# A change to a kernel

A Trainium2 kernel in raw Bass. Each change is traced through the code before it is run; then its result is given, and at the end why.

## The inputs

From the reference program:

~~~python
kernel_name = 'mk_prb_d1_jaxref_r8_8197c9'
_drawn_inputs = setup_inputs
def setup_inputs(seed: int=0):
    np.random.seed(seed)
    _w = jnp.asarray
    def _L0_attn_setup():
        import jax, jax.numpy as jnp
        import numpy as np
        D_MODEL = 256
        H = 16
        D_K = D_MODEL // H
        key = jax.random.key(seed)
        ks = jax.random.split(key, 9)
        b, n, d = (2, 256, D_MODEL)
        s = 1.0 / np.sqrt(d)
        return {'x': jax.random.normal(ks[0], (b, n, d), jnp.float32), 'Wq': jax.random.normal(ks[1], (d, d), jnp.float32) * s, 'bq': jax.random.normal(ks[2], (d,), jnp.float32) * 0.01, 'Wk': jax.random.normal(ks[3], (d, d), jnp.float32) * s, 'bk': jax.random.normal(ks[4], (d,), jnp.float32) * 0.01, 'Wv': jax.random.normal(ks[5], (d, d), jnp.float32) * s, 'bv': jax.random.normal(ks[6], (d,), jnp.float32) * 0.01, 'Wo': jax.random.normal(ks[7], (d, d), jnp.float32) * s, 'bo': jax.random.normal(ks[8], (d,), jnp.float32) * 0.01}
    _L0_attn_in = _L0_attn_setup()
    def _L0_ffn_setup():
        import jax, jax.numpy as jnp
        import numpy as np
        H = 256
        E = 16
        K = 4
        I = 176
        IS = 176 * 2
        B, S = (1, 128)
        key = jax.random.key(seed)
        ks = jax.random.split(key, 9)
        scale = 0.02
        return {'hidden_states': jax.random.normal(ks[0], (B, S, H), dtype=jnp.float32), 'gate_w': jax.random.normal(ks[1], (E, H), dtype=jnp.float32) * scale, 'w_gate': jax.random.normal(ks[2], (E, H, I), dtype=jnp.float32) * scale, 'w_up': jax.random.normal(ks[3], (E, H, I), dtype=jnp.float32) * scale, 'w_down': jax.random.normal(ks[4], (E, I, H), dtype=jnp.float32) * scale, 'sw_gate': jax.random.normal(ks[5], (H, IS), dtype=jnp.float32) * scale, 'sw_up': jax.random.normal(ks[6], (H, IS), dtype=jnp.float32) * scale, 'sw_down': jax.random.normal(ks[7], (IS, H), dtype=jnp.float32) * scale}
    _L0_ffn_in = _L0_ffn_setup()
    _d = {'L0_attn_x': _L0_attn_in['x'], 'L0_attn_Wq': _L0_attn_in['Wq'], 'L0_attn_bq': _L0_attn_in['bq'], 'L0_attn_Wk': _L0_attn_in['Wk'], 'L0_attn_bk': _L0_attn_in['bk'], 'L0_attn_Wv': _L0_attn_in['Wv'], 'L0_attn_bv': _L0_attn_in['bv'], 'L0_attn_Wo': _L0_attn_in['Wo'], 'L0_attn_bo': _L0_attn_in['bo'], 'L0_ffn_gate_w': _L0_ffn_in['gate_w'], 'L0_ffn_w_gate': _L0_ffn_in['w_gate'], 'L0_ffn_w_up': _L0_ffn_in['w_up'], 'L0_ffn_w_down': _L0_ffn_in['w_down'], 'L0_ffn_sw_gate': _L0_ffn_in['sw_gate'], 'L0_ffn_sw_up': _L0_ffn_in['sw_up'], 'L0_ffn_sw_down': _L0_ffn_in['sw_down']}
    _x0 = _d['L0_attn_x']
    _d['L0_attn_x'] = jax.random.normal(jax.random.fold_in(jax.random.key(seed), 1), (4, 1024, 256), dtype=_x0.dtype)
    del _x0
    return _d
def setup_inputs(seed=0):
    import zlib
    import numpy as np
    out = dict(_drawn_inputs(seed))
    spreads = {}
    factors = {'L0_attn_bq': 64.0,
     'L0_attn_bk': 64.0,
     'L0_attn_bv': 36.409,
     'L0_attn_bo': 39.848,
     'L0_ffn_gate_w': 8.0,
     'L0_ffn_w_gate': 8.0,
     'L0_ffn_w_up': 8.0,
     'L0_ffn_w_down': 7.998,
     'L0_ffn_sw_gate': 2.907,
     'L0_ffn_sw_up': 2.878,
     'L0_ffn_sw_down': 2.875,
     'L0_attn_Wq': 3.5,
     'L0_attn_Wk': 3.512,
     'L0_attn_Wv': 2.761}
    for name, (base, spread) in spreads.items():
        noise = np.random.default_rng([zlib.crc32(name.encode()), seed]).standard_normal(out[name].shape)
        drawn = base * np.exp(spread * noise) if base else spread * noise
        out[name] = jnp.asarray(drawn.astype(out[name].dtype))
    for name, factor in factors.items():
        out[name] = (out[name] * factor).astype(out[name].dtype)
    return out
~~~

## The kernel

This version passes the check below. Parts that the changes do not touch are left out, as marked.

~~~python
from contextlib import ExitStack
import concourse.bass as bass
from concourse import mybir
F32 = mybir.dt.float32
F16 = mybir.dt.float16
BF16 = mybir.dt.bfloat16
I32 = mybir.dt.int32
U32 = mybir.dt.uint32
ALU = mybir.AluOpType
ACT = mybir.ActivationFunctionType
AX = mybir.AxisListType
P = 128
XS = 64.0
WS = 256.0
# ... lines 15 to 23 left out
def token_mixer_with_experts(nc, x, wq, bq, wk, bk, wv, bv, wo, bo,
                             gate_w, w_gate, w_up, w_down, sw_gate, sw_up, sw_down, out):
    B, N, D = x.shape
    T = B * N
    E, _, I = w_gate.shape
    SH = sw_gate.shape[1] // I
    EW = E + SH
    H, DK = 16, D // 16
    TOPK = 4
    HC = D // P
    IP = I // 2
    TT = T // P
    CH = 512
    NCH = T // CH
    TPC = CH // P
    HG = H // 4
    NG = B * HG
    KT = N // P
    QC = N // CH
    UT = T * TOPK // P + E
# ... lines 44 to 59 left out
    with keep:
        def alloc(ctx):
            def sb(name, shape, dt=F32):
                return ctx.enter_context(nc.sbuf_tensor(name, shape, dt))
            def ps(name, shape, dt=F32):
                return ctx.enter_context(nc.psum_tensor(name, shape, dt))
            def sem(name):
                return ctx.enter_context(nc.semaphore(name))
            return sb, ps, sem
        sb, _, sem = alloc(keep)
        ident16 = sb("ident16", [P, P], F16)
        idh = sb("idh", [P, 2, P], BF16)
        ident = sb("ident", [P, P])
        gu_w = sb("gu_w", [P, EW, 2, HC, 2 * I], F16)
        dn_w = sb("dn_w", [IP, EW, 2, 2, D], F16)
# ... lines 75 to 84 left out
        qk_in = [sem(f"qk_in{i}") for i in range(NB)]
        v_in = [sem(f"v_in{i}") for i in range(NB)]
        s = Kernel()
        s.x, s.wq, s.bq, s.wk, s.bk, s.wv, s.bv, s.wo = x, wq, bq, wk, bk, wv, bv, wo
        s.bo, s.gate_w, s.w_gate, s.w_up, s.w_down, s.sw_gate, s.sw_up, s.sw_down = bo, gate_w, w_gate, w_up, w_down, sw_gate, sw_up, sw_down
        s.xf, s.out, s.xrow_d, s.xcol_d, s.q_d, s.k_d, s.v_d, s.slot_d = xf, out, xrow_d, xcol_d, q_d, k_d, v_d, slot_d
        s.rsum_d, s.alloc, s.ident16, s.idh, s.ident, s.gu_w, s.dn_w, s.woP = rsum_d, alloc, ident16, idh, ident, gu_w, dn_w, woP
        s.maskq, s.keepk, s.logits, s.entry, s.slot_i, s.tile_e, s.B, s.N = maskq, keepk, logits, entry, slot_i, tile_e, B, N
# ... lines 93 to 99 stand in the diff
        attention_and_experts(nc, s)
class Kernel:
# ... lines 102 to 114 left out
def prepare(nc, s):
    D, E, HC, H, DK, TT, TPC, CH, NCH = s.D, s.E, s.HC, s.H, s.DK, s.TT, s.TPC, s.CH, s.NCH
    I, IP, HG, SH = s.I, s.IP, s.HG, s.SH
    MO = D // P
    assert SH == 2 and NCH % 2 == 0 and NCH >= 6 and s.QC == 2 and s.HG == 2 * MO
    with ExitStack() as ctx:
        sb, ps, sem = s.alloc(ctx)
# ... lines 122 to 124 left out
        gT32 = sb("gT32", [P, HC, E])
        g16 = sb("g16", [P, 2, HC, E], F16)
        bqk = sb("bqk", [P, 2, MO])
        bvb = sb("bvb", [P, D])
        gu = sb("gu_stage", [P, SH, HC, 2, I])
        dn = sb("dn_stage", [IP, SH, 2, D])
        X = sb("X", [P, 2, TPC, D])
        XN = sb("XN", [P, TPC, D])
        XR = sb("XR", [P, 2, TPC, 2, D], F16)
        XT = sb("XT", [P, 2, TPC, 2, HC, P], F16)
        st6 = sb("st6", [P, TPC, 6])
        mv = sb("mv", [P, TPC, 2])
        rv = sb("rv", [P, TPC])
        re_ = sb("re_", [P, TPC])
# ... lines 139 to 144 stand in the diff
        Vg = V[:, :, :].rearrange("p (g j h) e -> p g j h e", g=HG, j=TPC)
        tp = [ps(f"tp{i}", [P, 2, 4 * P], F16) for i in range(2)]
        qk = [ps(f"qk{i}", [P, CH]) for i in range(2)]
        vp = [ps(f"vp{i}", [P, 2, D]) for i in range(2)]
        lg = ps("lg", [P, TPC, E])
        gt = ps("gt", [P, HC, E])
        const_set = sem("const_set"); const_made = sem("const_made"); wo_clear = sem("wo_clear"); wo_in = sem("wo_in")
        gu_in = [sem(f"gu_in{i}") for i in range(SH)]; hi_made = sem("hi_made"); lo_made = sem("lo_made")
        w_in = sem("w_in"); w_scaled = sem("w_scaled"); b_in = sem("b_in"); w_hi = sem("w_hi"); w_lo = sem("w_lo"); v_ones = sem("v_ones"); k_ones = sem("k_ones"); half_made = sem("half_made"); b_scaled = sem("b_scaled")
# ... lines 154 to 160 stand in the diff
        xr_st = [sem("xr_st0"), sem("xr_st1")]; xt_st = [sem("xt_st0"), sem("xt_st1")]; qk_st = [sem(f"qk_st{i}") for i in range(4)]; v_st = sem("v_st")
        block = ctx.enter_context(nc.Block())
# ... lines 163 to 165 left out
            return t.rearrange("p o c n -> p (o c) n")
        def expert_parts(e):
# ... lines 168 to 173 stand in the diff
        def _(sp):
            for i, w in enumerate((s.wq, s.wk, s.wv)):
                sp.dma_start(w32[:, i], w.rearrange("(c p) n -> p c n", p=P)).then_inc(w_in, 16)
            sp.dma_start(g32[:, :], s.gate_w).then_inc(b_in, 16)
            for i, b in enumerate((s.bq, s.bk)):
# ... lines 179 to 183 left out
            sp.dma_start(bvb[:, :], s.bv.rearrange("(a n) -> a n", a=1).broadcast_to([P, D])).then_inc(b_in, 16)
# ... lines 185 to 190 left out
            def store_rows(c):
                sp.wait_ge(xlo, TPC * (c + 1))
                sp.dma_start(s.xrow_d[c * CH:(c + 1) * CH, :].rearrange("(j p) d -> p j d", p=P),
                             XR[:, c % 2].rearrange("p j a d -> p j (a d)")).then_inc(xr_st[c % 2], 16)
            def step(c):
# ... lines 196 to 215 left out
            for p in range(2):
                sp.wait_ge(xr_st[p], 8 * NCH)
                sp.wait_ge(xt_st[p], 8 * NCH)
            for i in range(4):
                sp.wait_ge(qk_st[i], 16 * NCH)
            sp.wait_ge(v_st, 16 * NCH)
        @block.gpsimd
        def _(pool):
            def load_x(c):
                if c >= 2:
# ... lines 226 to 235 stand in the diff
                pool.memset(t[:, :], 0.0)
            for t in (s.idh, s.maskq):
                pool.memset(t[:, :, :], 0.0)
            last = pool.memset(s.keepk[:, :], 3.0e38)
            last.then_inc(const_set, 1)
            pool.wait_ge(const_set, 1)
            for t in (s.ident16, s.ident):
# ... lines 243 to 251 stand in the diff
                pool.memset(s.Vs[:, b, s.KT * s.VW:], 0.0)
            pool.wait_ge(const_made, 1)
            def halves(t, compare, fill, sign):
                for e in range(2):
                    part = t[64 * e:64 * e + 64]
                    pool.affine_select(out=part, in_=part, compare_op=compare, fill=fill, base=0,
# ... lines 258 to 262 left out
            halves(s.idh, ALU.not_equal, 1.0, 1)
            halves(s.maskq, ALU.is_ge, MASKED, 1)
# ... lines 265 to 281 stand in the diff
        @block.scalar
        def _(act):
            def root(c):
                act.wait_ge(rv_done, c + 1)
                act.activation(rstd[:, :], rv[:, :], ACT.Sqrt, scale=XS * XS).then_inc(rstd_done, 1)
            def rows_high(c):
                for j in range(TPC):
                    act.wait_ge(xn_done, TPC * c + j + 1)
                    if j == 0 and c >= 2:
                        act.wait_ge(xr_st[c % 2], 16 * (c // 2))
                    act.activation(XR[:, c % 2, j, 0], XN[:, j], ACT.Copy).then_inc(xhi, 1)
            def columns(c):
                for j in range(TPC):
                    if j % 2 == 0:
                        act.wait_ge(turned, TPC * c + j + 2)
                    if j == 0 and c >= 2:
                        act.wait_ge(xt_st[c % 2], 16 * (c // 2))
# ... lines 299 to 309 stand in the diff
                    act.wait_ge(f2_done, 4 * c + i - 1)
                bias = bqk[:, i // 2, i % MO:i % MO + 1]
                act.activation(F[:, i % 2], qk[i % 2][:, :], ACT.Identity, scale=QS / (XS * WS), bias=bias)
                if c:
                    act.wait_ge(qk_st[i], 16 * c)
# ... lines 315 to 323 stand in the diff
                               scale=1.0 / (XS * WS)).then_inc(lg_out, 1)
# ... lines 325 to 336 stand in the diff
                    to = F[:, i, h * D:(h + 1) * D].rearrange("p (g e r j) -> p e g r j", g=HG, e=2, j=2)
                    of = w32[:, i, h].rearrange("p (g j e r) -> p e g r j", g=HG, e=2, j=2)
                    for e in range(2):
                        act.activation(to[:, e], of[:, e], ACT.Copy, scale=WS).then_inc(w_scaled, 1)
            for i in range(2):
# ... lines 342 to 363 stand in the diff
                    dve.bn_stats(st6[:, j], X[:, c % 2, j]).then_inc(stats, 1)
                if c:
                    dve.wait_ge(xn_done, TPC * c)
                for j in range(TPC):
                    dve.wait_ge(stats, TPC * c + j + 1)
                    dve.bn_aggr(mv[:, j], st6[:, j]).then_inc(aggr, 1)
                dve.wait_ge(aggr, TPC * (c + 1))
                dve.tensor_scalar(re_[:, :], mv[:, :, 1], LN_EPS, None, ALU.add).then_inc(ve_done, 1)
# ... lines 372 to 382 stand in the diff
                    dve.tensor_scalar(XN[:, j], X[:, c % 2, j], mv[:, j, 0:1], rfin[:, j:j + 1],
                                      ALU.subtract, ALU.mult).then_inc(xn_done, 1)
            def rows_low(c):
                for j in range(TPC):
                    dve.wait_ge(xhi, TPC * c + j + 1)
                    dve.tensor_tensor(XR[:, c % 2, j, 1], XN[:, j], XR[:, c % 2, j, 0], ALU.subtract).then_inc(xlo, 1)
            def low_half(c, i):
                dve.wait_ge(f1_done, 4 * c + i + 1)
                dve.tensor_tensor(F2[:, i, 1], F[:, i % 2], F2[:, i, 0], ALU.subtract).then_inc(f2_done, 1)
            def values(c, i):
# ... lines 393 to 395 left out
                for g in range(HG):
                    gc = slice(4 * g * DK, 4 * (g + 1) * DK)
                    dve.scalar_tensor_tensor(
                        out=Vg[:, g, 2 * i:2 * i + 2, :, 0:DK],
# ... lines 400 to 433 stand in the diff
                dve.tensor_tensor(flat(w16[:, i, 1]), F[:, i], flat(w16[:, i, 0]), ALU.subtract).then_inc(w_lo, 1)
# ... lines 435 to 451 stand in the diff
        @block.tensor
        def _(pe):
            def turn(c):
                for j in range(TPC):
                    pe.wait_ge(xlo, TPC * c + j + 1)
                    if j == 0 and c:
                        pe.wait_ge(xt_done, TPC * c)
                    for a in range(2):
                        for h in range(HC):
                            o = (a * HC + h) * P
# ... lines 462 to 464 left out
            def step(c):
                p = c % 2
                pe.wait_ge(xt_done, TPC * (c + 1))
                for i in range(4):
# ... lines 469 to 472 left out
                    for a, b in PASSES:
                        for h in range(HC):
# ... lines 475 to 478 left out
                if later(c, 1) is not None:
# ... lines 480 to 485 stand in the diff
                        x = pe.matmul(lg[:, j], XT[:, p, j, a, h], g16[:, b, h], start=n == 0,
                                      stop=n == len(terms) - 1)
                x.then_inc(lg_done, 1)
                for i in range(2):
                    if c:
                        pe.wait_ge(v_out, 2 * HG * c)
                    for j in range(2):
                        n = 0
                        for a, b in PASSES:
                            for h in range(HC):
# ... lines 496 to 499 left out
            pe.wait_ge(const_made, 1)
            turn(0)
            pe.wait_ge(b_in, 16 * (2 * HG + 2))
# ... lines 503 to 509 stand in the diff
    TT, E, TOPK, UT, RS = s.TT, s.E, s.TOPK, s.UT, s.RS
    with ExitStack() as ctx:
        sb, ps, sem = s.alloc(ctx)
# ... lines 513 to 536 left out
        base = sb("base", [P, E])
# ... lines 538 to 555 left out
        const = sem("r_const"); step = sem("r_step"); expd = sem("r_exp"); mm = sem("r_mm")
        routed = sem("routed"); zeroed = sem("zeroed"); c0 = sem("r_c0")
# ... lines 558 to 561 left out
        def _(pool):
# ... lines 563 to 580 left out
        def _(sp):
# ... lines 582 to 585 left out
        def _(act):
# ... lines 587 to 589 left out
        def _(pe):
# ... lines 591 to 599 left out
        def _(dve):
            done = [0]
            def then(ins):
                done[0] += 1
                ins.then_inc(step, 1)
                dve.wait_ge(step, done[0])
# ... lines 606 to 664 left out
def attention_and_experts(nc, s):
    D, N, B, H, DK, HG, NG, KT, QC, CH, TT = s.D, s.N, s.B, s.H, s.DK, s.HG, s.NG, s.KT, s.QC, s.CH, s.TT
    STK, STM, VW = s.STK, s.STM, s.VW
    E, SH, I, IP, HC, UT, TOPK, T = s.E, s.SH, s.I, s.IP, s.HC, s.UT, s.TOPK, s.T
    Qs, Ks, Vs, qk_in, v_in = s.Qs, s.Ks, s.Vs, s.qk_in, s.v_in
    assert N == 2 * CH and HG == 4 and QC == 2
    with ExitStack() as ctx:
        sb, ps, sem = s.alloc(ctx)
        PB = 3
        probs = sb("probs", [P, PB, 4 * CH])
        part = sb("part", [P, 2, 2, 2, 2, KT])
# ... lines 676 to 682 left out
        YA = sb("YA", [P, KT, D])
        slots = sb("slots", [P, UT, 2], I32)
        GB, AHEAD = 8, 10
        XG = sb("XG", [P, GB, 2, HC, P], F16)
# ... lines 687 to 701 left out
        outs = ps("outs", [P, 2, D])
        mxp = smp[0:4 * KT, 0, 0:P]
        xp = turn[:, 0:2 * P].bitcast(F16)
        hp = turn[0:IP, 2 * P:4 * P]
        yp = outs[:, 0]
# ... lines 707 to 719 stand in the diff
        NV = TT * SH + UT
# ... lines 721 to 735 left out
        DIAG = [st for st, (q, t, _) in enumerate(STEPS) if t * P >= q * CH]
        SCP = []
        for st, (_, _, q0) in enumerate(STEPS):
            SCP += [(st, (0, 1))] if CH - q0 <= CH // 2 else [(st, (0,)), (st, (1,))]
        assert len(SCP) == SLOTS and MP == TURN
        LAST = [max(n for n, x in enumerate(SCP) if x[0] == st) for st in range(NST)]
        def values_at(n):
# ... lines 743 to 751 stand in the diff
            k = g % HG * SLOTS + n - PROJECT_FROM
# ... lines 753 to 763 left out
        def spread_units():
# ... lines 765 to 770 left out
            first, second, i, used = {}, {}, 0, 0
# ... lines 772 to 791 left out
        def adds_before_half(b, h):
            k = half_after(b, h)
            return 1 + k // 2 + 1 + sum(1 for x in HALF_AFTER if x < k)
        ALL_ADDS = (1 + UT // 2 + len(HALF_AFTER), UT // 2)
        a_const = sem("a_const")
        smax_done = sem("smax_done"); red_done = sem("red_done"); rmax_done = sem("rmax_done")
        mT_done = sem("mT_done"); nm_a = sem("nm_a"); nm_done = sem("nm_done"); nm_in = sem("nm_in")
        st_done = sem("st_done"); exp_done = sem("exp_done"); pv_done = sem("pv_done"); oe_done = sem("oe_done")
        sums_in = sem("sums_in"); rec_done = sem("rec_done"); rec_st = sem("rec_st"); rb_in = sem("rb_in")
        ot_done = sem("ot_done"); wo_done = sem("wo_done"); ya_done = sem("ya_done")
        scattered = sem("scattered"); sl_in = sem("sl_in")
        xg_in = [sem(f"xg_in{i}") for i in range(GB)]
# ... lines 804 to 810 stand in the diff
        out_st = [sem(f"out_st{i}") for i in range(YB)]
        block = ctx.enter_context(nc.Block())
        @block.gpsimd
        def _(pool):
            pool.memset(part[:, :, 1], -3.0e38).then_inc(a_const, 1)
            pool.memset(YA[:, 0], 0.0).then_inc(a_const, 1)
# ... lines 817 to 820 left out
            pool.dma_start(s.out[T:T + P, :], YA[:, 0]).then_inc(added[0], 16)
# ... lines 822 to 834 left out
            def scatter_add(r):
                pool.wait_ge(yo_done, ST + r + 1)
                if adds_before(r):
                    pool.wait_ge(added[r % 2], 16 * adds_before(r))
                pool.indirect_dma_start((s.out, s.acc_d)[r % 2], bass.IndirectOffsetOnAxis(ap=slots[:, r, 0:1], axis=0),
                                        Y[:, r % YB], None, compute_op=ALU.add).then_inc(added[r % 2], 16)
            def add_attention(b, h, adds):
                t0 = h * KT // 2
                pool.wait_ge(ya_done, b * KT + t0 + KT // 2)
                pool.wait_ge(added[0], 16 * adds)
# ... lines 845 to 851 stand in the diff
                pool.wait_ge(out_st[i], 16 * ST // YB)
            pool.wait_ge(cleared, 32)
# ... lines 854 to 863 left out
            for c in range(2):
                pool.wait_ge(added[c], 16 * ALL_ADDS[c])
            for b in range(B):
                pool.dma_start(s.out[b * N:(b + 1) * N, :], s.acc_d[b * N:(b + 1) * N, :],
                               accum_op=ALU.add, max_dma_last_dim=8192).then_inc(merged, 16)
# ... lines 869 to 871 left out
            pool.wait_ge(added[0], 16 * (ALL_ADDS[0] + 2))
        @block.sync
        def _(sp):
# ... lines 875 to 887 left out
            def spread_reciprocals(g):
                sp.wait_ge(rec_done, g + 1)
                sp.dma_start(s.rsum_d[g % 2].rearrange("h (p c) -> (h p) c", p=32), recs[:, :]).then_inc(rec_st, 16)
                sp.wait_ge(rec_st, 16 * (g + 1))
# ... lines 892 to 906 stand in the diff
                sp.dma_start(XC[:, t % 2].rearrange("p a c t -> p (a c t)"), s.xcol_d[t]).then_inc(xc_in[t % 2], 16)
            def late_columns(t):
                sp.wait_ge(xp_done, UT - GB + t - ST + 1)
                sp.dma_start(XG[:, t - ST].rearrange("p a c t -> p (a c t)"), s.xcol_d[t]).then_inc(late_in[t - ST], 16)
# ... lines 911 to 923 left out
            def after_second(v):
                if 0 < v <= SU and (v - 1) % SH == SH - 1:
                    t = (v - 1) // SH
# ... lines 927 to 930 left out
            sp.dma_start(s.acc_d.rearrange("(t p) d -> p t d", p=P),
                         YA[:, 0:1].broadcast_to([P, TT + 1, D])).then_inc(cleared, 16)
            sp.dma_start(s.out[ST * P:T, :], s.xf[ST * P:T, :]).then_inc(cleared, 16)
# ... lines 934 to 940 stand in the diff
                    if n == 0 and g + 2 < NG:
                        if g:
                            sp.wait_ge(st_done, SLOTS * g)
# ... lines 944 to 954 left out
                    if (g, n) in FIRST:
# ... lines 956 to 964 stand in the diff
        @block.tensor
        def _(pe):
            def masks(banks, col, mask, halves):
                for a, begin, end in halves:
                    for e in range(2):
                        rows = slice(64 * e, 64 * e + 64)
# ... lines 971 to 992 left out
            def turn_max(g):
                pe.wait_ge(rmax_done, g + 1)
                pe.transpose(mxp, rmax[:, g % 2, :], s.ident[:, :]).then_inc(mT_done, 1)
            def score_piece(g, n):
# ... lines 997 to 1002 left out
                if SLOTS * g + n:
                    pe.wait_ge(exp_done, SLOTS * g + n)
# ... lines 1005 to 1011 left out
            def values(g, st):
# ... lines 1013 to 1021 left out
                else:
                    pe.wait_ge(exp_done, SLOTS * g + LAST[st] + 1)
# ... lines 1024 to 1068 left out
            def load_expert(r):
                experts[r] = pe.value_load(s.tile_e[0:1, r:r + 1], min_val=0, max_val=E - 1)
            def expert_of(v):
                return experts[v - SU] if shared_of(v) is None else E + v % SH
            def gate_up(v):
# ... lines 1074 to 1076 left out
                if u is not None:
                    x = u // SH
                    if u % SH == 0:
# ... lines 1080 to 1082 left out
                            pe.wait_ge(late_in[x - ST], 16)
                    columns = XC[:, x % 2] if x < ST else XG[:, x - ST]
# ... lines 1085 to 1092 stand in the diff
                for a, b in PASSES:
                    for h in range(HC):
                        last = pe.matmul(gup[:, 0:2 * I], columns[:, a, h], weights_of(s.gu_w, e, b, h, slice(0, 2 * I)),
# ... lines 1096 to 1175 left out
        def _(dve):
# ... lines 1177 to 1187 left out
            def send_to_rows(g):
# ... lines 1189 to 1192 left out
                dve.scalar_tensor_tensor(out=nm[:, p, 1], in0=mxp, scalar=-1.0 / ONES, in1=nm[:, p, 0], op0=ALU.mult,
                                         op1=ALU.subtract).then_inc(nm_done, 1)
# ... lines 1195 to 1204 left out
            def normalise(g):
                b, hg = g // HG, g % HG
                dve.wait_ge(rb_in, 64 * (g + 1))
                if hg == 0 and b:
                    dve.wait_ge(wo_done, KT * b)
                for q in range(QC):
                    dve.tensor_tensor(OT[:, hg, q * CH:(q + 1) * CH], rb[:, q], oe[:, q], ALU.mult).then_inc(ot_done, 1)
# ... lines 1212 to 1217 left out
            def normalise_last(q):
                dve.wait_ge(spread, q + 1)
                dve.wait_ge(oe_done, QC * (NG - 1) + q + 1)
                dve.tensor_tensor(OT[:, HG - 1, q * CH:(q + 1) * CH], smp[:, q, :], oe[:, q], ALU.mult).then_inc(ot_done, 1)
            def silu_times_up(v):
                dve.wait_ge(th_done, v + 1)
                dve.scalar_tensor_tensor(out=sg[:, :], in0=th[:, :], scalar=1.0, in1=gup[:, 0:I],
                                         op0=ALU.add, op1=ALU.mult).then_inc(sg_done, 1)
# ... lines 1226 to 1228 left out
                dve.scalar_tensor_tensor(out=hf[:, v % FB], in0=sg[:, :], scalar=0.5 * HS / (XS * WS) ** 2,
                                         in1=gup[:, I:2 * I], op0=ALU.mult, op1=ALU.mult).then_inc(hf_done, 1)
            def low_part(v):
                dve.wait_ge(hh_done, v + 1)
                dve.tensor_tensor(h16[:, v % 2, 1].rearrange("i c t -> i (c t)"), hp,
                                  h16[:, v % 2, 0].rearrange("i c t -> i (c t)"), ALU.subtract).then_inc(hl_done, 1)
            def shared_out(t):
                if t >= ST:
                    dve.wait_ge(y_done, SH * (t + 1) + UT)
                    if (t - ST) % (KT // 2) == 0:
                        dve.wait_ge(added[0], 16 * (adds_before_half(B - 2, (t - ST) // (KT // 2)) + 1))
                    dve.tensor_scalar(YA[:, t - ST], yp, 1.0 / (HS * WS), None, ALU.mult).then_inc(yo_done, 1)
                    return
                dve.wait_ge(y_done, SH * (t + 1))
# ... lines 1243 to 1245 left out
                dve.scalar_tensor_tensor(out=Y[:, t % YB], in0=yp, scalar=1.0 / (HS * WS), in1=xs[:, t % 2],
                                         op0=ALU.mult, op1=ALU.add).then_inc(yo_done, 1)
            def attention_out(b, t):
                dve.wait_ge(wo_done, b * KT + t + 1)
                if b == B - 1:
                    with_shared(t, early)
                    return
# ... lines 1253 to 1259 stand in the diff
                dve.tensor_tensor(YA[:, t], bank, YA[:, t], ALU.add).then_inc(ya_done, 1)
            def mask_probs(g, st):
                w = CH - STEPS[st][2]
                block = probs[:, st % PB, 0:4 * w].rearrange("p (h w) -> p h w", h=4)[:, :, 0:P]
# ... lines 1264 to 1275 stand in the diff
                    shared_out(u // SH)
            dve.wait_ge(a_const, 1)
# ... lines 1278 to 1281 left out
            for g in range(NG):
                for n in range(SLOTS):
                    a, z = FIRST.get((g, n)), SECOND.get((g, n))
                    if a is not None and z is not None:
# ... lines 1286 to 1293 left out
                    if project_at(g, n) is not None:
# ... lines 1295 to 1298 left out
                    if a is not None:
                        silu_times_up(a)
# ... lines 1301 to 1309 stand in the diff
                        normalise(g - 1)
                    if n == OUT0:
# ... lines 1312 to 1326 left out
        def _(act):
            def exps(g, n):
                st, pairs = SCP[n]
                w = CH - STEPS[st][2]
                act.wait_ge(st_done, SLOTS * g + n + 1)
# ... lines 1332 to 1334 left out
                if len(pairs) == 2:
                    to = probs[:, st % PB, 0:4 * w].rearrange("p (j e w) -> p e j w", j=2, e=2)
                    of = stp[:, :, 0:2 * w].rearrange("p e (j w) -> p e j w", j=2)
                else:
                    j = pairs[0]
# ... lines 1340 to 1351 stand in the diff
                    act.wait_ge(sg_done, v)
                act.activation(th[:, :], gup[:, 0:I], ACT.Tanh, scale=0.5 / (XS * WS)).then_inc(th_done, 1)
            def high_part(v):
# ... lines 1355 to 1357 left out
                act.activation(h16[:, v % 2, 0].rearrange("i c t -> i (c t)"), hp, ACT.Copy).then_inc(hh_done, 1)
            def columns(r):
                act.wait_ge(xp_done, r + 1)
                act.wait_ge(gu_done, SU + r - 1)
                act.activation(XC[:, r % 2].rearrange("p a c t -> p (a c t)"), xp, ACT.Copy).then_inc(xc_done, 1)
# ... lines 1363 to 1366 left out
            def routed_out(r):
# ... lines 1368 to 1372 left out
                else:
                    act.wait_ge(added[r % 2], 16 * (adds_before(r - YB) + 1))
                weight = slots[:, :, :].bitcast(F32)[:, r, 1:2]
                act.activation(Y[:, r % YB], yp, ACT.Copy, scale=weight).then_inc(yo_done, 1)
            for g in range(NG):
                for n in range(SLOTS):
                    a, z = FIRST.get((g, n)), SECOND.get((g, n))
                    if a is not None and z is not None:
                        second_half(z)
                    exps(g, n)
                    if a is not None:
                        if SU <= a + 1 < SU + UT:
                            columns(a + 1 - SU)
# ... lines 1386 to 1394 stand in the diff
def kernel(**inputs):
# ... lines 1396 to 1411 left out
~~~

## The check

Each version is built for the chip and then run in the instruction-level simulator with its race detector on. The run must end, and the outputs must be finite and agree with the reference within bounds. A version can fail by a data race, a semaphore race, a deadlock, NaN or inf, wrong values, a read of memory that it has not written, or a refusal by the build. The simulator fills memory that was never written with NaN and refuses most reads of bytes that still belong to an earlier tile.

## Change 1, to the kernel above

~~~diff
--- before.py
+++ after.py
@@ -93,7 +93,6 @@
         s.D, s.T, s.E, s.I, s.SH, s.EW, s.H, s.DK = D, T, E, I, SH, EW, H, DK
         s.TOPK, s.HC, s.IP, s.TT, s.CH, s.NCH, s.TPC, s.HG = TOPK, HC, IP, TT, CH, NCH, TPC, HG
         s.NG, s.KT, s.QC, s.UT, s.RS, s.STK, s.STM = NG, KT, QC, UT, RS, STK, STM
-        s.EARLY = NCH - 1
         s.VW, s.Qs, s.Ks, s.Vs, s.qk_in, s.v_in, s.acc_d = VW, Qs, Ks, Vs, qk_in, v_in, acc_d
         prepare(nc, s)
         route(nc, s)
@@ -139,6 +138,7 @@
         rstd = sb("rstd", [P, TPC])
         nw = sb("nw", [P, 3, TPC])
         rfin = sb("rfin", [P, TPC])
+        spare = sb("spare", [P, 1])
         F = sb("F", [P, 2, CH])
         F2 = sb("F2", [P, 4, HALVES, CH], F16)
         V = sb("V", [P, HG * TPC * 4, DK + 1])
@@ -154,7 +154,7 @@
         gt_done = sem("gt_done"); gt_out = sem("gt_out")
         x_in = [sem("x_in0"), sem("x_in1")]
         stats = sem("stats"); aggr = sem("aggr"); ve_done = sem("ve_done"); rv_done = sem("rv_done")
-        rstd_done = sem("rstd_done"); nw_done = sem("nw_done"); xn_done = sem("xn_done"); xhi = sem("xhi"); xlo = sem("xlo")
+        rstd_done = sem("rstd_done"); nw_done = sem("nw_done"); rfin_done = sem("rfin_done"); xn_done = sem("xn_done"); xhi = sem("xhi"); xlo = sem("xlo")
         turned = sem("turned"); xt_done = sem("xt_done")
         qk_done = sem("qk_done"); f1_done = sem("f1_done"); f2_done = sem("f2_done"); v_done = sem("v_done"); v_out = sem("v_out")
         lg_done = sem("lg_done"); lg_out = sem("lg_out")
@@ -168,6 +168,9 @@
             e = slice(e, e + 1) if isinstance(e, int) else bass.ds(e, 1)
             return ([one(s.gu_w[:, e, a]).rearrange("p c (a i) -> p c a i", a=2) for a in range(2)],
                     [one(s.dn_w[:, e, a]) for a in range(2)])
+        SPLITS = [[E, E + 1]] + [[2 * c - 2, 2 * c - 1] for c in range(1, NCH - 2)] + [[10, 11, 12], [13, 14, 15]]
+        ORDER = [e for step in SPLITS for e in step]
+        assert sorted(ORDER) == list(range(E + SH))
         def later(c, ahead):
             return c + ahead if c + ahead < NCH else None
         @block.sync
@@ -226,10 +229,29 @@
                     pool.wait_ge(xn_done, TPC * (c - 1))
                 pool.dma_start(X[:, c % 2], s.xf[c * CH:(c + 1) * CH, :].rearrange("(j p) d -> p j d", p=P))\
                     .then_inc(x_in[c % 2], 16)
-            def load_expert(n, g, u, d):
+            def load_expert(k):
+                e, n = ORDER[k], k % 2
+                if k >= 2:
+                    pool.wait_ge(lo_made, 2 * (k - 1))
+                if e < E:
+                    g, u, d = s.w_gate[e], s.w_up[e], s.w_down[e]
+                else:
+                    c = slice((e - E) * I, (e - E + 1) * I)
+                    g, u, d = s.sw_gate[:, c], s.sw_up[:, c], s.sw_down[c, :]
                 pool.dma_start(gu[:, n, :, 0, :], g.rearrange("(c p) i -> p c i", p=P)).then_inc(gu_in[n], 16)
                 pool.dma_start(gu[:, n, :, 1, :], u.rearrange("(c p) i -> p c i", p=P)).then_inc(gu_in[n], 16)
                 pool.dma_start(dn[:, n], d.rearrange("(c p) n -> p c n", p=IP)).then_inc(gu_in[n], 16)
+            def newton(c):
+                def then(i, ins):
+                    ins.then_inc(nw_done, 1)
+                    pool.wait_ge(nw_done, 3 * c + i + 1)
+                pool.wait_ge(rstd_done, c + 1)
+                then(0, pool.tensor_tensor(nw[:, 0], rstd[:, :], rstd[:, :], ALU.mult))
+                then(1, pool.tensor_tensor(nw[:, 1], nw[:, 0], re_[:, :], ALU.mult))
+                then(2, pool.tensor_scalar(nw[:, 2], nw[:, 1], -0.5 / (XS * XS), 1.5, ALU.mult, ALU.add))
+                if c:
+                    pool.wait_ge(xn_done, TPC * c)
+                pool.tensor_tensor(rfin[:, :], rstd[:, :], nw[:, 2], ALU.mult).then_inc(rfin_done, 1)
             for c in range(2):
                 load_x(c)
             for t in (s.ident16, s.ident):
@@ -243,9 +265,9 @@
                 last = pool.affine_select(out=t[:, :], in_=t[:, :], compare_op=ALU.not_equal, fill=1.0, base=0,
                                           pattern=[[-1, P]], channel_multiplier=1)
             last.then_inc(const_made, 1)
-            for n in range(SH):
-                c = slice(n * I, (n + 1) * I)
-                load_expert(n, s.sw_gate[:, c], s.sw_up[:, c], s.sw_down[c, :])
+            for k in range(SH):
+                load_expert(k)
+            newton(0)
             pool.memset(V[:, :, DK:DK + 1], 1.0).then_inc(v_ones, 1)
             pool.memset(s.woP[:, :, :], 0.0).then_inc(wo_clear, 1)
             for b in range(NB):
@@ -265,17 +287,22 @@
             pool.affine_select(out=s.keepk[:, :], in_=s.keepk[:, :], compare_op=ALU.is_ge, fill=0.0, base=0,
                                pattern=[[1, P]], channel_multiplier=-1).then_inc(const_made, 1)
             pool.wait_ge(const_made, 2)
+            load_x(2)
+            newton(1)
+            load_x(3)
+            newton(2)
             def step(c):
+                if later(c, 2) is not None and c:
+                    newton(c + 2)
                 if c + 4 < NCH:
                     load_x(c + 4)
                 if c < 2 or c >= NCH - 2:
                     for b in range(c % 2, NB, 2):
                         pool.memset(s.Ks[:, b, 0 if c < 2 else 1], ONES).then_inc(k_ones, 1)
-                for e in (range(2) if c == 0 else (c + 1,) if c + 1 < s.EARLY else ()):
-                    pool.wait_ge(lo_made, 2 * (e + 1))
-                    load_expert(e % 2, s.w_gate[e], s.w_up[e], s.w_down[e])
-            for c in range(2, 4):
-                load_x(c)
+                first = sum(len(x) for x in SPLITS[:c])
+                for k in range(first, first + len(SPLITS[c])):
+                    if k + 2 < len(ORDER):
+                        load_expert(k + 2)
             for c in range(NCH):
                 step(c)
             pool.wait_ge(k_ones, 2 * NB)
@@ -299,11 +326,11 @@
                         act.wait_ge(v_done, 2 * (c - 1))
                     act.activation(XT[:, c % 2, j].rearrange("p a c t -> p (a c t)"), tp[j // 2][:, j % 2],
                                    ACT.Copy).then_inc(xt_done, 1)
-            def weights_high(e, n, loads):
-                (gh, _), (dh, _) = expert_parts(e)
-                act.wait_ge(gu_in[n], 48 * loads)
-                act.activation(gh, gu[:, n], ACT.Copy, scale=WS).then_inc(hi_made, 1)
-                act.activation(dh, dn[:, n], ACT.Copy, scale=WS).then_inc(hi_made, 1)
+            def weights_high(k):
+                (gh, _), (dh, _) = expert_parts(ORDER[k])
+                act.wait_ge(gu_in[k % 2], 48 * (k // 2 + 1))
+                act.activation(gh, gu[:, k % 2], ACT.Copy, scale=WS).then_inc(hi_made, 1)
+                act.activation(dh, dn[:, k % 2], ACT.Copy, scale=WS).then_inc(hi_made, 1)
             def product(c, i):
                 act.wait_ge(qk_done, 4 * c + i + 1)
                 if 4 * c + i >= 2:
@@ -315,9 +342,19 @@
                 act.activation(F2[:, i, 0], qk[i % 2][:, :], ACT.Identity, scale=QS / (XS * WS),
                                bias=bias).then_inc(f1_done, 1)
             def step(c):
-                for i in range(4):
-                    product(c, i)
-                if later(c, 2) is not None:
+                product(c, 0)
+                if c and later(c, 2) is not None:
+                    root(c + 2)
+                product(c, 1)
+                if c == 0:
+                    rows_high(1)
+                    act.wait_ge(gt_out, 1)
+                    act.activation(g16[:, 0], gT32[:, :, :], ACT.Copy, scale=WS).then_inc(w_hi, 1)
+                product(c, 2)
+                product(c, 3)
+                if c == 0:
+                    root(2)
+                elif later(c, 2) is not None:
                     rows_high(c + 2)
                 act.wait_ge(lg_done, c + 1)
                 act.activation(s.logits[:, c * TPC:(c + 1) * TPC, :], lg[:, :, :], ACT.Copy,
@@ -325,12 +362,13 @@
                 if later(c, 1) is not None:
                     columns(c + 1)
                 if c == 0:
-                    for n in range(SH):
-                        weights_high(E + n, n, 1)
-                else:
-                    weights_high(c - 1, (c - 1) % 2, (c - 1) // 2 + 2)
-                if later(c, 3) is not None:
-                    root(c + 3)
+                    rows_high(2)
+                first = sum(len(x) for x in SPLITS[:c])
+                for k in range(first, first + len(SPLITS[c])):
+                    weights_high(k)
+            act.wait_ge(const_made, 1)
+            act.activation(spare[:, :], s.ident[:, 0:1], ACT.Sqrt)
+            root(0)
             act.wait_ge(w_in, 48)
             for i in range(2):
                 for h in range(HC):
@@ -342,22 +380,14 @@
                 act.wait_ge(w_scaled, 2 * HC * (i + 1))
                 act.activation(flat(w16[:, i, 0]), F[:, i], ACT.Copy).then_inc(w_hi, 1)
             act.activation(w16[:, 2, 0], w32[:, 2], ACT.Copy, scale=WS).then_inc(w_hi, 1)
-            root(0)
             rows_high(0)
+            root(1)
             columns(0)
-            root(1)
-            rows_high(1)
-            act.wait_ge(gt_out, 1)
-            act.activation(g16[:, 0], gT32[:, :, :], ACT.Copy, scale=WS).then_inc(w_hi, 1)
-            root(2)
             act.wait_ge(b_scaled, 1)
             for c in range(NCH):
                 step(c)
         @block.vector
         def _(dve):
-            def newton(c, i, ins):
-                ins.then_inc(nw_done, 1)
-                dve.wait_ge(nw_done, 4 * c + i + 1)
             def variances(c):
                 dve.wait_ge(x_in[c % 2], 16 * (c // 2 + 1))
                 for j in range(TPC):
@@ -372,11 +402,7 @@
                 dve.wait_ge(ve_done, c + 1)
                 dve.reciprocal(rv[:, :], re_[:, :]).then_inc(rv_done, 1)
             def normalise(c):
-                dve.wait_ge(rstd_done, c + 1)
-                newton(c, 0, dve.tensor_tensor(nw[:, 0], rstd[:, :], rstd[:, :], ALU.mult))
-                newton(c, 1, dve.tensor_tensor(nw[:, 1], nw[:, 0], re_[:, :], ALU.mult))
-                newton(c, 2, dve.tensor_scalar(nw[:, 2], nw[:, 1], -0.5 / (XS * XS), 1.5, ALU.mult, ALU.add))
-                newton(c, 3, dve.tensor_tensor(rfin[:, :], rstd[:, :], nw[:, 2], ALU.mult))
+                dve.wait_ge(rfin_done, c + 1)
                 if c:
                     dve.wait_ge(xlo, TPC * c)
                 for j in range(TPC):
@@ -400,34 +426,43 @@
                         in0=vp[i][:, :, gc].rearrange("p j (h e) -> p j h e", h=4), scalar=1.0 / (XS * WS),
                         in1=bvb[:, gc].rearrange("p (j h e) -> p j h e", j=1, h=4).broadcast_to([P, 2, 4, DK]),
                         op0=ALU.mult, op1=ALU.add).then_inc(v_out, 1)
-            def weights_low(e, n, k):
-                (gh, gl), (dh, dl) = expert_parts(e)
+            def weights_low(k):
+                (gh, gl), (dh, dl) = expert_parts(ORDER[k])
                 dve.wait_ge(hi_made, 2 * k + 1)
-                dve.scalar_tensor_tensor(out=gl, in0=gu[:, n], scalar=WS, in1=gh,
+                dve.scalar_tensor_tensor(out=gl, in0=gu[:, k % 2], scalar=WS, in1=gh,
                                          op0=ALU.mult, op1=ALU.subtract).then_inc(lo_made, 1)
                 dve.wait_ge(hi_made, 2 * k + 2)
-                dve.scalar_tensor_tensor(out=dl, in0=dn[:, n], scalar=WS, in1=dh,
+                dve.scalar_tensor_tensor(out=dl, in0=dn[:, k % 2], scalar=WS, in1=dh,
                                          op0=ALU.mult, op1=ALU.subtract).then_inc(lo_made, 1)
             def step(c):
-                ahead = later(c, 2) is not None
                 low_half(c, 0)
-                if ahead:
+                if c and later(c, 2) is not None:
                     normalise(c + 2)
-                for i in range(1, 4):
-                    low_half(c, i)
-                if ahead:
+                low_half(c, 1)
+                if c == 0:
+                    rows_low(1)
+                    variances(2)
+                    dve.wait_ge(w_hi, 4)
+                    dve.scalar_tensor_tensor(out=g16[:, 1], in0=gT32[:, :, :], scalar=WS, in1=g16[:, 0],
+                                             op0=ALU.mult, op1=ALU.subtract).then_inc(w_lo, 1)
+                low_half(c, 2)
+                low_half(c, 3)
+                if c == 0:
+                    normalise(2)
+                elif later(c, 2) is not None:
                     rows_low(c + 2)
                 values(c, 0)
                 values(c, 1)
                 if c == 0:
-                    for n in range(SH):
-                        weights_low(E + n, n, n)
-                else:
-                    weights_low(c - 1, (c - 1) % 2, c + 1)
+                    rows_low(2)
                 if later(c, 3) is not None:
                     variances(c + 3)
+                first = sum(len(x) for x in SPLITS[:c])
+                for k in range(first, first + len(SPLITS[c])):
+                    weights_low(k)
             variances(0)
             normalise(0)
+            variances(1)
             rows_low(0)
             for i in range(2):
                 dve.wait_ge(w_hi, i + 1)
@@ -435,17 +470,11 @@
             dve.wait_ge(w_hi, 3)
             dve.scalar_tensor_tensor(out=w16[:, 2, 1], in0=w32[:, 2], scalar=WS, in1=w16[:, 2, 0],
                                      op0=ALU.mult, op1=ALU.subtract).then_inc(w_lo, 1)
-            variances(1)
             normalise(1)
-            rows_low(1)
             dve.wait_ge(gt_done, 1)
             dve.tensor_copy(gT32[:, :, :], gt[:, :, :]).then_inc(gt_out, 1)
-            dve.wait_ge(w_hi, 4)
-            dve.scalar_tensor_tensor(out=g16[:, 1], in0=gT32[:, :, :], scalar=WS, in1=g16[:, 0],
-                                     op0=ALU.mult, op1=ALU.subtract).then_inc(w_lo, 1)
             dve.wait_ge(b_in, 16 * (2 * HG + 2))
             dve.tensor_scalar(bqk[:, :, :], bqk[:, :, :], QS, None, ALU.mult).then_inc(b_scaled, 1)
-            variances(2)
             dve.wait_ge(v_ones, 1)
             for c in range(NCH):
                 step(c)
@@ -480,6 +509,8 @@
                     turn(c + 1)
                 if c:
                     pe.wait_ge(lg_out, c)
+                else:
+                    pe.wait_ge(w_lo, 4)
                 for j in range(TPC):
                     terms = [(a, b, h) for a in range(2) for b in range(2) for h in range(HC)]
                     for n, (a, b, h) in enumerate(terms):
@@ -503,7 +534,7 @@
             for c in range(HC):
                 last = pe.transpose(gt[:, c], g32[:, c * P:(c + 1) * P], s.ident[0:E, 0:E])
             last.then_inc(gt_done, 1)
-            pe.wait_ge(w_lo, 4)
+            pe.wait_ge(w_lo, 3)
             for c in range(NCH):
                 step(c)
 def route(nc, s):
@@ -707,13 +738,6 @@
         wop = outs[:, 1]
         early = smp[:, 1, 0:D]
         last_tiles = [stp[:, 0, 0:D], stp[:, 1, 0:D], gup[:, 0:D], turn[:, 0:D]]
-        stage = [XG[:, :, :, :, :].rearrange("p g a c t -> p (g a c t)").bitcast(F32),
-                 YA[:, :, :].rearrange("p t d -> p (t d)")]
-        GUW = HC * 2 * I
-        gu_stage = [t[:, 0:GUW].rearrange("p (c a i) -> p c a i", c=HC, a=2) for t in stage]
-        dn_stage = [t[0:IP, GUW:GUW + 2 * D].rearrange("p (c n) -> p c n", c=2) for t in stage]
-        WEIGHTS_FROM, WEIGHTS_STEP = 2, 5
-        LATER = E - s.EARLY
         SLOTS = 20
         ST = TT - KT
         SU = ST * SH
@@ -743,9 +767,6 @@
             return [st for st in range(NST) if LAST[st] + 1 == n]
         def shared_of(v):
             return v if v < SU else v - UT if v >= SU + UT else None
-        def weights_at(g, n, half):
-            k = g * SLOTS + n - WEIGHTS_FROM - 2 * half
-            return k // WEIGHTS_STEP if k >= 0 and k % WEIGHTS_STEP == 0 and k // WEIGHTS_STEP < LATER else None
         def outs_before(v):
             return v // SH if v <= SU else ST + min(v - SU, UT) + max(0, v - SU - UT) // SH
         def project_at(g, n):
@@ -804,7 +825,6 @@
         xc_in = [sem("xc_in0"), sem("xc_in1")]; xs_in = [sem("xs_in0"), sem("xs_in1")]
         sel_made = sem("sel_made"); floored = sem("floored"); inverted = sem("inverted"); spread = sem("spread")
         late_in = [sem(f"late_in{i}") for i in range(GB)]
-        we_in = [sem("we_in0"), sem("we_in1")]; whi_done = sem("whi_done"); wlo_done = sem("wlo_done")
         xp_done = sem("xp_done"); xc_done = sem("xc_done"); gu_done = sem("gu_done"); th_done = sem("th_done")
         sg_done = sem("sg_done"); hf_done = sem("hf_done"); hT_done = sem("hT_done"); hh_done = sem("hh_done"); hl_done = sem("hl_done")
         y_done = sem("y_done"); yo_done = sem("yo_done"); added = [sem("added0"), sem("added1")]; merged = sem("merged"); cleared = sem("cleared"); masked = sem("masked")
@@ -845,7 +865,6 @@
                 row = (b * KT + t0) * P
                 pool.dma_start(s.out[row:row + CH, :].rearrange("(t p) d -> p t d", p=P),
                                YA[:, t0:t0 + KT // 2], accum_op=ALU.add).then_inc(added[0], 16)
-            pool.wait_ge(wlo_done, 2 * LATER)
             for r in range(GB):
                 gather(r)
             for i in range(YB):
@@ -892,15 +911,6 @@
                 for h in range(4):
                     sp.dma_start(rb[32 * h:32 * h + 32].rearrange("p q c -> p (q c)"),
                                  s.rsum_d[g % 2, h:h + 1, :].broadcast_to([32, N])).then_inc(rb_in, 16)
-            def load_weights(e):
-                if e >= 2:
-                    sp.wait_ge(wlo_done, 2 * (e - 1))
-                elif e == 1:
-                    sp.wait_ge(added[0], 16)
-                    sp.wait_ge(cleared, 32)
-                for a, w in enumerate((s.w_gate, s.w_up)):
-                    sp.dma_start(gu_stage[e % 2][:, :, a, :], w[s.EARLY + e].rearrange("(c p) i -> p c i", p=P)).then_inc(we_in[e % 2], 16)
-                sp.dma_start(dn_stage[e % 2], s.w_down[s.EARLY + e].rearrange("(c p) n -> p c n", p=IP)).then_inc(we_in[e % 2], 16)
             def shared_columns(t):
                 if t >= 2:
                     sp.wait_ge(gu_done, SH * (t - 1))
@@ -934,7 +944,6 @@
             for t in range(2):
                 shared_columns(t)
                 shared_rows(t)
-            load_weights(0)
             send_max(0)
             for g in range(NG):
                 for n in range(SLOTS):
@@ -956,9 +965,6 @@
                         after_first(FIRST[g, n])
                     if (g, n) in SECOND:
                         after_second(SECOND[g, n])
-                    e = weights_at(g, n, 0)
-                    if e is not None and e + 1 < LATER:
-                        load_weights(e + 1)
             for i in range(YB):
                 sp.wait_ge(out_st[i], 16 * ST // YB)
             sp.wait_ge(cleared, 32)
@@ -1085,8 +1091,6 @@
                 else:
                     x = v - SU
                     pe.wait_ge(xc_done, x + 1)
-                    if x == 0:
-                        pe.wait_ge(wlo_done, 2 * LATER)
                     columns = XC[:, x % 2]
                 e = expert_of(v)
                 n = 0
@@ -1253,7 +1257,6 @@
                 if t % (KT // 2) == 0:
                     dve.wait_ge(added[0], 16 * (adds_before_half(b - 1, t // (KT // 2)) + 1 if b else 1))
                     dve.wait_ge(cleared, 32)
-                    dve.wait_ge(wlo_done, 2 * LATER)
                 dve.tensor_copy(YA[:, t], wop).then_inc(ya_done, 1)
             def with_shared(t, bank):
                 dve.wait_ge(yo_done, ST + UT + t + 1)
@@ -1264,12 +1267,6 @@
                 dve.wait_ge(exp_done, SLOTS * g + LAST[st] + 1)
                 dve.tensor_tensor(block, block, s.keepk[:, :].rearrange("p (h k) -> p h k", h=1).broadcast_to([P, 4, P]),
                                   ALU.min).then_inc(masked, 1)
-            def weights_low(e, part):
-                dve.wait_ge(whi_done, 2 * e + part + 1)
-                of, to = ((gu_stage[e % 2], s.gu_w[:, s.EARLY + e].rearrange("p b c (a i) -> p b c a i", a=2)),
-                          (dn_stage[e % 2], s.dn_w[:, s.EARLY + e]))[part]
-                dve.scalar_tensor_tensor(out=to[:, 1], in0=of, scalar=WS, in1=to[:, 0], op0=ALU.mult,
-                                         op1=ALU.subtract).then_inc(wlo_done, 1)
             def after_second(v):
                 u = shared_of(v - 1) if v else None
                 if u is not None and u % SH == SH - 1:
@@ -1301,9 +1298,6 @@
                     elif z is not None:
                         low_part(z)
                         after_second(z)
-                    for half in range(2):
-                        if weights_at(g, n - 1, half) is not None:
-                            weights_low(weights_at(g, n - 1, half), half)
                     if n == RECIPS and g:
                         reciprocals(g - 1)
                     if n == FINISH and g:
@@ -1340,12 +1334,6 @@
                     to = probs[:, st % PB, 2 * j * w:(2 * j + 2) * w].rearrange("p (e w) -> p e w", e=2)
                     of = stp[:, :, 0:w]
                 act.activation(to, of, ACT.Exp, scale=float(DK) ** -0.5 / QS ** 2).then_inc(exp_done, 1)
-            def weights_high(e, part):
-                if part == 0:
-                    act.wait_ge(we_in[e % 2], 48 * (e // 2 + 1))
-                of, to = ((gu_stage[e % 2], s.gu_w[:, s.EARLY + e].rearrange("p b c (a i) -> p b c a i", a=2)),
-                          (dn_stage[e % 2], s.dn_w[:, s.EARLY + e]))[part]
-                act.activation(to[:, 0], of, ACT.Copy, scale=WS).then_inc(whi_done, 1)
             def gates(v):
                 act.wait_ge(gu_done, v + 1)
                 if v:
@@ -1386,9 +1374,6 @@
                         gates(a)
                     elif z is not None:
                         second_half(z)
-                    for half in range(2):
-                        if weights_at(g, n, half) is not None:
-                            weights_high(weights_at(g, n, half), half)
 _INS = ["L0_attn_x", "L0_attn_Wq", "L0_attn_bq", "L0_attn_Wk", "L0_attn_bk", "L0_attn_Wv", "L0_attn_bv",
         "L0_attn_Wo", "L0_attn_bo", "L0_ffn_gate_w", "L0_ffn_w_gate", "L0_ffn_w_up", "L0_ffn_w_down",
         "L0_ffn_sw_gate", "L0_ffn_sw_up", "L0_ffn_sw_down"]
~~~

### Trace

1. Inventory.
   - `s.EARLY` goes. `spare` [P,1] and semaphore `rfin_done` arrive.
   - `SPLITS`/`ORDER` index staging slots `gu`/`dn` by k%2.
   - Pool gains `newton` (`nw`, `rfin`, `rstd`, `re_`), a new `load_expert(k)`, and moved `load_x(2)`, `load_x(3)`.
   - ACT gets a new `step`, `weights_high(k)`, a Sqrt into `spare`, and moved roots, `rows_high` and `g16`.
   - DVE loses its Newton and gets a new `step` and `weights_low(k)`.
   - PE: `w_lo` 4 becomes 3 before the steps, with 4 before step 0's logits.
   - Attention: the `stage` views of `XG`/`YA`, `load_weights`, the weights calls, `we_in`, `whi_done`, `wlo_done` and their waits go.

2. Shapes. T = 4096, so NCH = 8, TPC = 4, E = 16, SH = 2. `SPLITS` is [16,17], then [0,1] to [8,9] for c = 1..5, then [10,11,12], [13,14,15]: 8 lists, 18 experts, and the assert holds. Every `gu_w`/`dn_w` expert is filled once in `prepare`. `spare` costs 4 bytes; the total cannot be formed from the printed lines.

3. Do the staging slots hold? `load_expert(k)` waits `lo_made` 2*(k-1), which is `weights_low(k-2)` complete; that followed `hi_made`, so both readers are finished. ACT waits `gu_in[k % 2]` at 48*(k//2+1): k=0 gives 48, k=2 gives 96, k=17 gives 432 on slot 1. Loads k and k+2 are never in flight together, so the count cannot be met by mixed increments.

4. Could the loads stall?
   - Pool step 0 issues k=2 (`lo_made` 2) and k=3 (4), both supplied at the end of DVE step 0.
   - Step 5 issues 12 and 13.
   - Step 6 handles k=12..14 and issues 14 (wait 26), 15 (28), 16 (30). DVE's `weights_low(14)` needs load 14, which needs only `weights_low(12)`, and load 12 is from step 5.
   - Step 7 issues 17 at wait 32, `weights_low(15)`, whose load came in step 6.

   No cycle here.

5. Newton on Pool. The operands are fp32 SBUF, and of the memory spaces the Trainium skill's GPSIMD page bars only PSUM for this engine. That page also warns that consecutive Pool instructions are no barrier between cores; each link here waits `nw_done` at 3*c+i+1, so c=0 waits 1,2,3, c=1 4,5,6 and c=7 22,23,24. `re_` is ready because `rstd_done` follows `rv_done`, which follows `ve_done`.

6. Overwrites around Newton.
   - `rfin`: `pool.wait_ge(xn_done, TPC * c)` closes it against `normalise(c-1)`.
   - `re_`/`rv`/`mv`: `variances(c)` waits `xn_done` 4*c before `bn_aggr`. That implies `rfin_done` c, so Pool's reads of `re_` ended and `root(c-1)` read `rv`.
   - `rstd`: `root(1)` follows `rows_high(0)`, which waits `xn_done` 4. `root(2)` follows `rows_high(1)`, value 8. `root(c+2)` for c≥1 follows the previous step's `rows_high(c+1)`, and at c=1 that is `rows_high(2)`, value 12.
   - `nw[:, 2]`: the last multiply has no wait of its own on Pool. Newton(1) follows `load_x(2)` (`xn_done` 4); newton(6) follows `load_x(7)` (24). Newton(7) has no load in step 4, yet `rstd_done` 8 comes from `root(7)`, after `rows_high(6)` saw `xn_done` 28, which needs newton(6)'s end.

   All are ordered by semaphores.

7. Startup walk.
   - Pool loads x 0 and 1, makes identities and raises `const_made`. ACT waits `const_made` 1 before reading `s.ident`, so the `spare` Sqrt reads written 0/1 values.
   - `variances(0)`, `root(0)`, newton(0) and `normalise(0)` need nothing later. `variances(1)` sees `xn_done` 4.
   - ACT does the weights, `rows_high(0)`, `root(1)`, `columns(0)`. DVE `rows_low(0)` waits on `rows_high(0)`, and ACT's weight work before it waits nothing from DVE.
   - `columns(0)` needs `turn(0)`, which needs `xlo` 4. `normalise(1)` needs newton(1), which Pool reaches after `load_x(2)`. `b_scaled` then frees ACT.

8. Step 0.
   - ACT: products 0 and 1, `rows_high(1)` (`xn_done` 8, already due), `g16` high after `gt_out`, giving `w_hi` 4.
   - DVE: low halves 0 and 1, `rows_low(1)`, `variances(2)` (`x_in[0]` 32), `w_hi` 4, `w_lo` 4. Products 2 and 3 need `f2_done` 1 and 2, both supplied before that pause.
   - PE: `turn(1)` waits `xlo` 8, given by `rows_low(1)`; the logits wait `w_lo` 4.
   - `root(2)` has `rv_done` 3 from `variances(2)`. Newton(2) follows `load_x(3)` at `xn_done` 8; `normalise(2)` gets `rfin_done` 3.
   - `columns(1)` follows, then `rows_high(2)` and `rows_low(2)`; `variances(3)` waits the load just named.

9. Does PE's lower `w_lo` count expose weights or `F`? The first three increments are `w16` 0, 1, 2 in DVE order; the fourth, `g16`, comes later, so 3 means all projections. `product(0,0)` overwriting `F[:, 0]` waits `qk_done`, which follows `w_lo` 3, so DVE's `F` reads finished. The `g16` low half is covered by the new else branch.

10. Middle and last steps.
    - Step 3: ACT product 0, `root(5)` (`rv_done` 6 from step 2). Pool newton(5) begins its step 3; its step 2 ended with loads waiting on DVE step 2. DVE `normalise(5)` waits `xlo` 20 from step 2's `rows_low(4)`.
    - PE `turn(4)` needs `xlo` 20, also step 2.
    - Pool `load_x(7)` waits `xn_done` 24, which `normalise(5)` reaches.
    - Step 5 runs newton(7) and `normalise(7)`; steps 6 and 7 skip them on every engine through `later(c, 2)`.

    SP's `step` body is left out; the printed waits give it nothing now later than a wait it feeds: `rows_high(2)`'s `xr_st[0]` 16 is asked for later than before.

11. Attention removals.
    - The Pool wait before `gather` guarded `XG` as staging; with the views gone, nothing earlier writes `XG` in the printed lines.
    - PE's wait at x == 0 guarded `gu_w`/`dn_w`, now written entirely in `prepare`'s block, as the shared experts already were.
    - DVE's wait guarded `YA` staging; `added[0]` and `cleared` 32 remain ahead of the first `YA` write, covering the zero tile's DMA readers.
    - Pool still waits `cleared` 32 before adding.
    - No printed line still names `wlo_done`, `LATER` or `s.EARLY`. The body of `gather` and its slot wait are left out.

12. Weighing. No fault was found in the printed lines. The riskiest new access is Pool's read and write of `rstd`, `re_` and `rfin`, closed by `pool.wait_ge(xn_done, TPC * c)` together with `rfin_done` and ACT's `rows_high` waits. A remaining risk is a hang through SP's unseen order, or space. The forecast is a pass.

Verdict before the run: it passes the check (chance of passing: 86 in 100).

### Result

The version passed the check. It also gave the right result on a Trainium2 chip.

## Why change 1 passed

A near version failed with a data race:

~~~text
RaceCondition: Single-core race (core 0)
WRITE(ident) without proper synchronization with prior op READ(ident) which is Activation instruction #1, but this WRITE is only synchronized with Activation instructions through #0.
Prior Instruction I-408 : ACT Activation wait:S[const_set]>=1 out=[dt.float32@spare_set:[[1, 128], [1, 1]]] in=[dt.float32@ident_set:[[128, 128], [1, 1]], 0, 1, 0] func=ActivationFunctionType.Sqrt 
[cut]
~~~

From that version to this one:

~~~diff
--- before.py
+++ after.py
@@ -367,5 +367,5 @@
                 for k in range(first, first + len(SPLITS[c])):
                     weights_high(k)
-            act.wait_ge(const_set, 1)
+            act.wait_ge(const_made, 1)
             act.activation(spare[:, :], s.ident[:, 0:1], ACT.Sqrt)
             root(0)
~~~

The place that breaks most easily is the new scratch read `act.activation(spare[:, :], s.ident[:, 0:1], ACT.Sqrt)`. Pool writes `ident` twice: a zero memset, then, after `pool.wait_ge(const_set, 1)`, an in-place `affine_select` that sets the diagonal. The loop is `for t in (s.ident16, s.ident):`, so its `last` is the `ident` write, and `last.then_inc(const_made, 1)` signals that write's completion. `act.wait_ge(const_made, 1)` therefore puts the read after the last printed write of `ident`.

The near version waited for `const_set` instead. That orders only the memset before the read; the `affine_select` and the Sqrt then follow the same signal with nothing between them. The message says so: I-408 waits `S[const_set]>=1`, reads `ident_set`, and a WRITE of `ident` is not synchronized with it. The part of the message that is shown does not print the write's instruction. It is the `affine_select`, since the memset comes before `const_set` and waiting for the `affine_select`'s own signal removed the fault. The rule comes from the message and the code: a reader must wait for the last in-place write, not the first, unless that write itself waits for the reader.

Nothing printed reads `spare`. The near version's harm on a chip was not run.

Elsewhere the moved Newton chain is held by its `nw_done` waits, by `rfin_done`, and by `pool.wait_ge(xn_done, TPC * c)` before `rfin` is overwritten.

The trace in hindsight. The forecast was right. Step 7 met the deciding access: Pool "makes identities and raises `const_made`" and ACT waits for it. It closed the step on the bytes being written 0/1 values, not on the write after read that the near version hit, and step 12 ranked Pool's Newton accesses as riskier. Step 10 rested on SP's left-out `step` body, step 11 on the left-out `gather`, and step 2 left the space total open. The pass settles the doubts over a hang and over space for this program.

To carry over. When a change makes another engine read a constant that is built in several in-place writes, check that the read is ordered after the last write and not only after the first fill, or that the later writes wait for the read, even if the value read is thrown away.
